# A change to a kernel

A Trainium2 kernel in raw Bass. Each change is traced through the code before it is run; then its result is given, and at the end why.

## The inputs

From the reference program:

~~~python
kernel_name = 'mk_hybrid_d1_jaxref_r4_5c5912'
~~~

The reference program's inputs, by name, type and shape:

~~~text
L0_attn_a_x: float32 [8, 512, 256]
L0_attn_a_W_in: float32 [1024, 256]
L0_attn_a_conv_w: float32 [512, 4]
L0_attn_a_conv_b: float32 [512]
L0_attn_a_W_x: float32 [96, 512]
L0_attn_a_W_dt: float32 [512, 64]
L0_attn_a_b_dt: float32 [512]
L0_attn_a_A_log: float32 [512, 16]
L0_attn_a_D_param: float32 [512]
L0_attn_a_W_out: float32 [256, 512]
L0_attn_b_Wr: float32 [1024, 256]
L0_attn_b_br: float32 [1024]
L0_attn_b_Wk: float32 [1024, 256]
L0_attn_b_bk: float32 [1024]
L0_attn_b_Wv: float32 [1024, 256]
L0_attn_b_bv: float32 [1024]
L0_attn_b_Wo: float32 [256, 1024]
L0_attn_b_bo: float32 [256]
L0_attn_b_time_decay: float32 [1024]
L0_attn_b_U: float32 [1024]
L0_ffn_w_gate: int32 [768, 256]
L0_ffn_w_up: int32 [768, 256]
L0_ffn_w_down: int32 [256, 768]
~~~

## The kernel

This version passes the check below.

~~~python
import numpy as np
import concourse.bass as bass
from concourse import mybir
from contextlib import ExitStack
NSEQ, T, C = 8, 512, 256
DIN, NST, TAPS, RANK = 512, 16, 4, 64
HID = 768
ATT = 1024
P = 128
KC, JD, FM, CT, TT = C // P, DIN // P, HID // P, ATT // P, T // P
EPS_LN = 1e-5
EPS = float(np.exp(-1 / 12))
MIX = (EPS / 2.0, EPS + 0.3 / 11, EPS)
LO, HI = -20.0, 10.0
PC = {}
_at = 0
for _n, _w in (("conv_w", JD * TAPS), ("conv_b", JD), ("b_dt", JD), ("A_log", JD * NST), ("D", JD),
               ("br", CT), ("bk", CT), ("bv", CT), ("decay", CT), ("U", CT)):
    PC[_n] = _at
    _at += _w
NPAR = _at
STEPS = JD // 2 * NST
M_HEAD = ([("m_norm", 0)] + [("m_in", m) for m in range(2 * JD)] + [("m_conv", k) for k in range(TAPS)]
          + [("m_xproj", 0)])
M_DT = [("m_dt", j) for j in range(JD)]
M_SCAN = []
for _jp in range(JD // 2):
    M_SCAN += [("m_step", _jp * NST + n) for n in range(NST)] + [("m_gate", _jp)]
M_POST = [("m_post", 0)]
FFN1 = [("r_norm", 0)] + [("r_up", m) for m in range(FM)] + [("r_down", h) for h in range(2)]
MIXING = [("r_norm", 1), ("r_mix", 0)]
RECEPT = [("r_recept", c) for c in range(CT)]
KV = [("r_kv", c) for c in range(CT)] + [("r_kvlast", 0)] + [("r_wo", h) for h in range(2)]
FFN2 = [("r_norm", 2)] + [("r_up", FM + m) for m in range(FM)] + [("r_down", 2 + h) for h in range(2)]
WEIGHT = {"m_norm": 3, "m_in": 2, "m_conv": 2.5, "m_xproj": 6, "m_dt": 3, "m_step": 3.2, "m_gate": 2.5,
          "r_norm": 3, "r_up": 3.4, "r_down": 5, "r_mix": 5, "r_recept": 1.7, "r_kv": 8, "r_kvlast": 2, "r_wo": 7}
def merged(a, b):
    ta, tb = (sum(WEIGHT[k] for k, _ in x) for x in (a, b))
    out, i, j, da, db = [], 0, 0, 0.0, 0.0
    while i < len(a) or j < len(b):
        if j == len(b) or (i < len(a) and da / ta <= db / tb):
            da += WEIGHT[a[i][0]]
            out.append(a[i])
            i += 1
        else:
            db += WEIGHT[b[j][0]]
            out.append(b[j])
            j += 1
    return out
MAMBA = M_HEAD + M_DT + M_SCAN + M_POST
REST = FFN1 + MIXING + RECEPT + KV + FFN2
BOTH = (merged(FFN1, M_HEAD) + merged(MIXING, M_DT) + merged(RECEPT + KV + FFN2, M_SCAN) + M_POST)
def gate_banks():
    uses, n = {}, 0
    for unit, i in REST:
        if unit == "r_up":
            uses[i] = n
        n += {"r_norm": KC, "r_up": 1, "r_recept": 1, "r_kv": 2}.get(unit, 0)
    return uses
GATE_BANK = gate_banks()
class Signal:
    def __init__(self, sem, per, first=0):
        self.sem, self.per, self.first = sem, per, first
def at(signal, seq, count):
    return seq * signal.per + (signal.first + count)
def hybrid_block(nc, x, w_in, w_x, w_dt, w_out, w_gate, w_up, w_down, w_r, w_k, w_v, w_o, b_o, params,
                 ident_in, steps_left, out):
    f32, bf16, i32 = mybir.dt.float32, mybir.dt.bfloat16, mybir.dt.int32
    ALU, ACT = mybir.AluOpType, mybir.ActivationFunctionType
    x_v = x.rearrange("s (t p) c -> s p t c", p=P)
    out_v = out.rearrange("s (t p) c -> s p t c", p=P)
    with ExitStack() as ctx:
        def sb(name, shape, dt=f32):
            return ctx.enter_context(nc.sbuf_tensor(name, shape, dt))
        def bank(name):
            return ctx.enter_context(nc.psum_tensor(name, [P, T], f32))
        def signal(name, per, first=0):
            return Signal(ctx.enter_context(nc.semaphore(name)), per, first)
        win = sb("win", [P, KC, 2 * DIN])
        wx_dt = sb("wx_dt", [P, JD, RANK])
        wx_bc = sb("wx_bc", [P, JD, 3, 2 * NST])
        wdt = sb("wdt", [RANK, DIN])
        wout = sb("wout", [P, JD, C])
        wgate = sb("wgate", [P, KC, HID])
        wup = sb("wup", [P, KC, HID])
        wdown = sb("wdown", [P, FM, C])
        wr, wk, wv = (sb(n, [P, KC, ATT]) for n in ("wr", "wk", "wv"))
        wo = sb("wo", [P, CT, C])
        bo = sb("bo", [1, C])
        par = sb("par", [P, NPAR])
        neg_a = sb("neg_a", [P, JD * NST])
        neg_w = sb("neg_w", [P, CT])
        ubk = sb("ubk", [P, CT])
        half_br = sb("half_br", [P, CT])
        ident = sb("ident", [P, P])
        select = sb("select", [3 * 2 * NST, 2 * NST, P], bf16)
        t_left = sb("t_left", [P, T])
        ones = sb("ones", [P, P])
        minus_half = sb("minus_half", [P, TT])
        xin = sb("xin", [P, TT, C])
        xnT = sb("xnT", [P, KC, T])
        xs = sb("xs", [P, JD, T + TAPS - 1])
        xc = sb("xc", [P, JD, T])
        sz = sb("sz", [P, JD, T])
        dtx = sb("dtx", [P, JD, T])
        u1 = sb("u1", [P, 2, T])
        dtr = sb("dtr", [RANK, T])
        bcf = u1[0:3 * 2 * NST, 0, :]
        bc3 = sb("bc3", [3 * 2 * NST, T], bf16)
        b_all = sb("b_all", [P, 2, T])
        decay = sb("decay", [P, 4, T])
        bu = sb("bu", [P, 2, T])
        h = sb("h", [P, 3, T])
        hc = sb("hc", [P, 2, T])
        dt = xs[:, :, TAPS - 1:]
        xr = sb("xr", [P, TT, C])
        xT = sb("xT", [P, KC, T + 2])
        mix = sb("mix", [P, 3, KC, T])
        hf = mix[:, :, :, :].rearrange("p a k t -> p (a k) t")
        yr = sb("yr", [P, CT, T])
        kv = sb("kv", [P, 4, T])
        ek, vv, eu, ev = (kv[:, i, :] for i in range(4))
        xnr = kv[:, 0:2, :].rearrange("p a (t c) -> p (a t) c", c=C)
        xout = kv[:, 2:4, :].rearrange("p a (t c) -> p (a t) c", c=C)
        sums = sb("sums", [P, 2, T + 1])
        sg = sums[:, :, 1:]
        num, den, rec = (sb(n, [P, T]) for n in ("num", "den", "rec"))
        stats = {f: sb(f + "_stats", [P, TT, 6]) for f in "mr"}
        moments = {f: sb(f + "_moments", [P, TT, 2]) for f in "mr"}
        var_eps = {f: sb(f + "_var_eps", [P, TT]) for f in "mr"}
        rstd = {f: sb(f + "_rstd", [P, TT]) for f in "mr"}
        ps_m = bank("ps_m")
        ps_c = [bank(f"ps_c{i}") for i in range(2)]
        ps_y = [bank(f"ps_y{i}") for i in range(2)]
        ps_r = [bank(f"ps_r{i}") for i in range(2)]
        ps_v = bank("ps_v")
        weights_in = signal("weights_in", 0)
        par_in = signal("par_in", 0)
        ffn_in = signal("ffn_in", 0)
        pool_const = signal("pool_const", 0)
        setup_act = signal("setup_act", 0)
        setup_dve = signal("setup_dve", 0)
        carried = signal("carried", 0)
        x_loaded = signal("x_loaded", 32)
        out_stored = signal("out_stored", 16, first=16)
        n_stats = {"m": signal("m_stat", TT), "r": signal("r_stat", 3 * TT)}
        n_moments = {"m": signal("m_mom", TT), "r": signal("r_mom", 3 * TT)}
        n_var = {"m": signal("m_var", 1), "r": signal("r_var", 3)}
        n_rstd = {"m": signal("m_rstd_done", 1), "r": signal("r_rstd_done", 3)}
        n_normed = {"m": signal("m_normed", 1), "r": signal("r_normed", 3)}
        n_turned = {"m": signal("m_turned", KC), "r": signal("r_turned", 3 * KC)}
        m_full = signal("m_full", KC + 2 * JD + 2 + JD + STEPS)
        xs_ready = signal("xs_ready", JD)
        sz_ready = signal("sz_ready", JD)
        conv_tap = signal("conv_tap", JD * TAPS)
        xc_ready = signal("xc_ready", JD)
        dtr_ready = signal("dtr_ready", 1)
        bcf_ready = signal("bcf_ready", 1)
        bc_split = signal("bc_split", 5)
        sp_abs = signal("sp_abs", JD)
        sp_relu = signal("sp_relu", JD)
        sp_exp = signal("sp_exp", JD)
        sp_u = signal("sp_u", JD)
        sp_rest = signal("sp_rest", JD)
        sp_sum = signal("sp_sum", JD)
        sp_ln = signal("sp_ln", JD)
        dt_ready = signal("dt_ready", JD)
        dtx_ready = signal("dtx_ready", JD)
        b_ready = signal("b_ready", STEPS)
        decay_ready = signal("decay_ready", 2 * STEPS)
        bu_ready = signal("bu_ready", 2 * STEPS)
        scanned = signal("scanned", 2 * STEPS)
        hc_ready = signal("hc_ready", 2 * STEPS)
        y_added = signal("y_added", 2 * STEPS)
        c_full = signal("c_full", STEPS + 2)
        y_read = signal("y_read", JD)
        gated = signal("gated", JD)
        m_done = signal("m_done", 2)
        r_full = signal("r_full", 3 * KC + 2 * FM + 3 * CT)
        v_full = signal("v_full", 2 * FM + 6)
        v_read = signal("v_read", 2 * FM + 6)
        sg_ready = signal("sg_ready", 2 * FM)
        gate_read = signal("gate_read", FM)
        mix_scaled = signal("mix_scaled", 3 * KC)
        mix_ready = signal("mix_ready", 3 * KC)
        recept_ready = signal("recept_ready", CT)
        kb_ready = signal("kb_ready", CT)
        eu_ready = signal("eu_ready", CT)
        vv_ready = signal("vv_ready", CT)
        k_decayed = signal("k_decayed", CT)
        k_clipped = signal("k_clipped", CT)
        e_ready = signal("e_ready", CT)
        eu_clipped = signal("eu_clipped", CT)
        ev_ready = signal("ev_ready", CT)
        euv_ready = signal("euv_ready", CT)
        den_ready = signal("den_ready", CT)
        e_summed = signal("e_summed", CT)
        ev_summed = signal("ev_summed", CT)
        num_ready = signal("num_ready", CT)
        ln_ready = signal("ln_ready", CT)
        rec_ready = signal("rec_ready", CT)
        newton = signal("newton", 3 * CT)
        wkv_ready = signal("wkv_ready", CT)
        def col(name, i):
            return par[:, PC[name] + i:PC[name] + i + 1]
        def channel_tile(s):
            return 2 * (s // (2 * NST)) + s % 2
        def sequences(engine, run):
            run(MAMBA, 0, None)
            with engine.Fori(0, NSEQ - 1) as b:
                run(BOTH, b + 1, b)
            run(REST, None, NSEQ - 1)
        block = ctx.enter_context(nc.Block())
        @block.sync
        def _(sp):
            sp.sem_inc(out_stored.sem, 16)
            sp.dma_start(xin[:, :, :], x_v[0]).then_inc(x_loaded.sem, 16)
            sp.dma_start(par[:, :], params).then_inc(par_in.sem, 16)
            kp = "(k p) n -> p k n"
            sp.dma_start(ident[:, :], ident_in).then_inc(par_in.sem, 16)
            for dst, src in ((win[:, :, :], w_in.rearrange(kp, p=P)),
                             (wx_dt[:, :, :], w_x[:, 0:RANK].rearrange(kp, p=P)),
                             (wx_bc[:, :, 0, :], w_x[:, RANK:].rearrange(kp, p=P)),
                             (wx_bc[:, :, 1, :], w_x[:, RANK:].rearrange(kp, p=P)),
                             (wx_bc[:, :, 2, :], w_x[:, RANK:].rearrange(kp, p=P)),
                             (wdt[:, :], w_dt),
                             (wout[:, :, :], w_out.rearrange(kp, p=P)),
                             (wr[:, :, :], w_r.rearrange(kp, p=P)),
                             (wk[:, :, :], w_k.rearrange(kp, p=P)),
                             (wv[:, :, :], w_v.rearrange(kp, p=P)),
                             (wo[:, :, :], w_o.rearrange(kp, p=P)),
                             (bo[:, :], b_o)):
                sp.dma_start(dst, src).then_inc(weights_in.sem, 16)
            for dst, src in ((wgate, w_gate), (wup, w_up), (wdown, w_down)):
                sp.dma_start(dst[:, :, :].bitcast(i32), src.rearrange(kp, p=P)).then_inc(ffn_in.sem, 16)
            sp.dma_start(t_left[:, :], steps_left.to_broadcast([P, T])).then_inc(ffn_in.sem, 16)
            def reload(m):
                sp.wait_ge(n_turned["m"].sem, at(n_turned["m"], m, KC))
                sp.dma_start(xin[:, :, :], x_v[m]).then_inc(x_loaded.sem, 16)
            reload(0)
            with sp.Fori(0, NSEQ - 1) as b:
                sp.wait_ge(m_done.sem, at(m_done, b, 2))
                sp.dma_start(xin[:, :, :], x_v[b + 1]).then_inc(x_loaded.sem, 16)
                reload(b + 1)
                sp.wait_ge(v_read.sem, at(v_read, b, v_read.per))
                sp.dma_start(out_v[b], xout).then_inc(out_stored.sem, 16)
            sp.wait_ge(v_read.sem, at(v_read, NSEQ - 1, v_read.per))
            sp.dma_start(out_v[NSEQ - 1], xout).then_inc(out_stored.sem, 16)
            sp.wait_ge(out_stored.sem, at(out_stored, NSEQ - 1, 16))
        @block.gpsimd
        def _(pool):
            pool.memset(select[:, :, :], 0.0).then_inc(pool_const.sem, 1)
            pool.memset(minus_half[:, :], -0.5).then_inc(pool_const.sem, 1)
            pool.memset(ones[:, :], 1.0).then_inc(pool_const.sem, 1)
            pool.memset(xs[:, :, 0:TAPS - 1], 0.0).then_inc(pool_const.sem, 1)
            pool.memset(xT[:, :, 0:1], 0.0).then_inc(pool_const.sem, 1)
            pool.memset(xT[:, :, T + 1:T + 2], 0.0).then_inc(pool_const.sem, 1)
            pool.memset(sums[:, :, 0:1], 0.0).then_inc(pool_const.sem, 1)
            pool.wait_ge(pool_const.sem, 7)
            for part in range(3):
                rows = select[2 * NST * part:2 * NST * (part + 1), :, :]
                pool.affine_select(out=rows, in_=rows, compare_op=ALU.not_equal, fill=1.0, base=0,
                                   pattern=[[-1, 2 * NST], [0, P]], channel_multiplier=1)\
                    .then_inc(pool_const.sem, 1)
            pool.wait_ge(pool_const.sem, 10)
            def norm(f, seq, i):
                pool.wait_ge(n_var[f].sem, at(n_var[f], seq, i + 1))
                pool.tensor_tensor(rstd[f][:, :], var_eps[f][:, :], minus_half[:, :], ALU.pow)\
                    .then_inc(n_rstd[f].sem, 1)
            def run(units, m, r):
                for unit, i in units:
                    if unit == "m_norm":
                        norm("m", m, 0)
                    elif unit == "r_norm":
                        norm("r", r, i)
                    elif unit == "m_dt":
                        pool.wait_ge(dt_ready.sem, at(dt_ready, m, i + 1))
                        pool.tensor_tensor(dtx[:, i, :], dt[:, i, :], xc[:, i, :], ALU.mult)\
                            .then_inc(dtx_ready.sem, 1)
                    elif unit == "m_step":
                        pool.wait_ge(b_ready.sem, at(b_ready, m, i + 1))
                        if i == 0:
                            pool.wait_ge(dtx_ready.sem, at(dtx_ready, m, JD))
                        for s in (2 * i, 2 * i + 1):
                            if s >= 2:
                                pool.wait_ge(scanned.sem, at(scanned, m, s - 1))
                            pool.tensor_tensor(bu[:, s % 2, :], dtx[:, channel_tile(s), :], b_all[:, i % 2, :],
                                               ALU.mult).then_inc(bu_ready.sem, 1)
                    elif unit == "r_mix":
                        pool.wait_ge(n_turned["r"].sem, at(n_turned["r"], r, 2 * KC))
                        pool.sem_inc(carried.sem, 1)
                        for q in range(3):
                            for k in range(KC):
                                pool.tensor_scalar(mix[:, q, k, :], xT[:, k, 0:T], MIX[q], 1.0, ALU.mult, ALU.mult)\
                                    .then_inc(mix_scaled.sem, 1)
                    elif unit == "r_kv":
                        pool.wait_ge(eu_ready.sem, at(eu_ready, r, i + 1))
                        pool.sem_inc(carried.sem, 1)
                        pool.tensor_scalar(eu, eu, float(np.exp(np.float32(HI))), float(np.exp(np.float32(LO))),
                                           ALU.min, ALU.max).then_inc(eu_clipped.sem, 1)
                        pool.wait_ge(vv_ready.sem, at(vv_ready, r, i + 1))
                        pool.wait_ge(eu_clipped.sem, at(eu_clipped, r, i + 1))
                        if i:
                            pool.wait_ge(wkv_ready.sem, at(wkv_ready, r, i))
                        pool.tensor_tensor(num[:, :], eu, vv, ALU.mult).then_inc(euv_ready.sem, 1)
                        pool.wait_ge(e_ready.sem, at(e_ready, r, i + 1))
                        pool.tensor_tensor(ev, ek, vv, ALU.mult).then_inc(ev_ready.sem, 1)
                        pool.wait_ge(e_summed.sem, at(e_summed, r, i + 1))
                        pool.tensor_tensor(den[:, :], sums[:, 0, 0:T], eu, ALU.add).then_inc(den_ready.sem, 1)
            sequences(pool, run)
        @block.scalar
        def _(act):
            act.wait_ge(par_in.sem, 32)
            a0 = PC["A_log"]
            act.activation(neg_a[:, :], par[:, a0:a0 + JD * NST], ACT.Exp).then_inc(setup_act.sem, 1)
            act.wait_ge(pool_const.sem, 7)
            act.wait_ge(setup_dve.sem, 7)
            def turned(f, seq, i, src, full, first, dst):
                for k in range(KC):
                    act.wait_ge(full.sem, at(full, seq, first + k + 1))
                    act.copy(dst[k], src[k][:, :]).then_inc(n_turned[f].sem, 1)
            def reciprocal(r, c):
                act.wait_ge(den_ready.sem, at(den_ready, r, c + 1))
                act.activation(rec[:, :], den[:, :], ACT.Ln).then_inc(ln_ready.sem, 1)
                act.wait_ge(ln_ready.sem, at(ln_ready, r, c + 1))
                act.activation(rec[:, :], rec[:, :], ACT.Exp, scale=-1.0).then_inc(rec_ready.sem, 1)
            def run(units, m, r):
                mf, rf = [0], [0]
                def from_m():
                    mf[0] += 1
                    act.wait_ge(m_full.sem, at(m_full, m, mf[0]))
                    return ps_m
                def from_r():
                    rf[0] += 1
                    act.wait_ge(r_full.sem, at(r_full, r, rf[0]))
                    return ps_r[(rf[0] - 1) % 2]
                for unit, i in units:
                    if unit == "m_norm":
                        for k in range(KC):
                            src = from_m()
                            act.copy(xnT[:, k, :], src[:, :]).then_inc(n_turned["m"].sem, 1)
                    elif unit == "m_in":
                        src = from_m()
                        if i < JD:
                            act.copy(xs[:, i, TAPS - 1:], src[:, :]).then_inc(xs_ready.sem, 1)
                        else:
                            act.activation(sz[:, i - JD, :], src[:, :], ACT.Silu).then_inc(sz_ready.sem, 1)
                    elif unit == "m_xproj":
                        for j in range(JD):
                            act.wait_ge(conv_tap.sem, at(conv_tap, m, JD * (TAPS - 1) + j + 1))
                            act.activation(xc[:, j, :], xc[:, j, :], ACT.Silu).then_inc(xc_ready.sem, 1)
                        src = from_m()
                        act.copy(dtr[:, :], src[0:RANK, :]).then_inc(dtr_ready.sem, 1)
                        src = from_m()
                        act.copy(bcf[:, :], src[0:6 * NST, :]).then_inc(bcf_ready.sem, 1)
                    elif unit == "m_dt":
                        if i == 0:
                            act.preload_act_table_set("natural_log_exp_and_others")
                        src, bias = from_m(), col("b_dt", i)
                        act.activation(dtx[:, i, :], src[:, :], ACT.Abs, bias=bias).then_inc(sp_abs.sem, 1)
                        act.activation(dt[:, i, :], src[:, :], ACT.Relu, bias=bias).then_inc(sp_relu.sem, 1)
                        act.wait_ge(sp_abs.sem, at(sp_abs, m, i + 1))
                        act.activation(dtx[:, i, :], dtx[:, i, :], ACT.Exp, scale=-1.0).then_inc(sp_exp.sem, 1)
                        act.wait_ge(sp_rest.sem, at(sp_rest, m, i + 1))
                        act.activation(u1[:, i % 2, :], u1[:, i % 2, :], ACT.Ln).then_inc(sp_ln.sem, 1)
                    elif unit == "m_step":
                        if i >= 2:
                            act.wait_ge(bu_ready.sem, at(bu_ready, m, 2 * i - 2))
                        src = from_m()
                        act.copy(b_all[:, i % 2, :], src[:, :]).then_inc(b_ready.sem, 1)
                        if i == 0:
                            act.wait_ge(dt_ready.sem, at(dt_ready, m, JD))
                        for s in (2 * i, 2 * i + 1):
                            j, n = channel_tile(s), i % NST
                            if s >= 4:
                                act.wait_ge(scanned.sem, at(scanned, m, s - 3))
                            act.activation(decay[:, s % 4, :], dt[:, j, :], ACT.Exp,
                                           scale=neg_a[:, j * NST + n:j * NST + n + 1]).then_inc(decay_ready.sem, 1)
                    elif unit == "r_norm":
                        for k in range(KC):
                            src = from_r()
                            act.copy(xT[:, k, 1:T + 1], src[:, :]).then_inc(n_turned["r"].sem, 1)
                    elif unit == "r_up":
                        src = from_r()
                        if i % FM >= 2:
                            act.wait_ge(v_read.sem, at(v_read, r, i - 1 + (4 if i >= FM else 0)))
                        if i < FM:
                            act.activation(sg[:, i % 2, :], src[:, :], ACT.Silu).then_inc(sg_ready.sem, 1)
                        else:
                            act.activation(sg[:, i % 2, :], src[:, :], ACT.Tanh, scale=0.5).then_inc(sg_ready.sem, 1)
                    elif unit == "r_recept":
                        src = from_r()
                        act.activation(yr[:, i, :], src[:, :], ACT.Tanh, bias=half_br[:, i:i + 1], scale=0.5)\
                            .then_inc(recept_ready.sem, 1)
                    elif unit == "r_kv":
                        if i == 0:
                            act.preload_act_table_set("natural_log_exp_and_others")
                        src = from_r()
                        if i:
                            act.wait_ge(e_summed.sem, at(e_summed, r, i))
                            act.wait_ge(den_ready.sem, at(den_ready, r, i))
                        else:
                            act.wait_ge(out_stored.sem, at(out_stored, r, 0))
                        act.activation(ek, src[:, :], ACT.Identity, bias=col("bk", i)).then_inc(kb_ready.sem, 1)
                        act.activation(eu, src[:, :], ACT.Exp, bias=ubk[:, i:i + 1]).then_inc(eu_ready.sem, 1)
                        src = from_r()
                        act.activation(vv, src[:, :], ACT.Identity, bias=col("bv", i)).then_inc(vv_ready.sem, 1)
                        if i:
                            reciprocal(r, i - 1)
                        act.wait_ge(k_clipped.sem, at(k_clipped, r, i + 1))
                        act.activation(ek, ek, ACT.Exp).then_inc(e_ready.sem, 1)
                    elif unit == "r_kvlast":
                        reciprocal(r, CT - 1)
            sequences(act, run)
        @block.vector
        def _(dve):
            dve.wait_ge(par_in.sem, 32)
            d0, k0, q0 = PC["decay"], PC["bk"], PC["U"]
            dve.tensor_scalar(neg_w[:, :], par[:, d0:d0 + CT], 0.0, -1.0, ALU.max, ALU.mult)\
                .then_inc(setup_dve.sem, 1)
            dve.tensor_tensor(ubk[:, :], par[:, q0:q0 + CT], par[:, k0:k0 + CT], ALU.add).then_inc(setup_dve.sem, 1)
            r0 = PC["br"]
            dve.tensor_scalar(half_br[:, :], par[:, r0:r0 + CT], 0.5, None, ALU.mult).then_inc(setup_dve.sem, 1)
            dve.wait_ge(setup_act.sem, 1)
            dve.tensor_scalar(neg_a[:, :], neg_a[:, :], -1.0, None, ALU.mult).then_inc(setup_dve.sem, 1)
            dve.wait_ge(ffn_in.sem, 64)
            for w in (wgate, wup, wdown):
                dve.tensor_scalar(w[:, :, :], w[:, :, :].bitcast(i32), float(np.float32(1.0 / 127.0)), None, ALU.mult)\
                    .then_inc(setup_dve.sem, 1)
            dve.wait_ge(pool_const.sem, 7)
            def norm(f, seq, i, src, dst):
                for t in range(TT):
                    dve.bn_stats(stats[f][:, t, :], src[:, t, :]).then_inc(n_stats[f].sem, 1)
                for t in range(TT):
                    dve.wait_ge(n_stats[f].sem, at(n_stats[f], seq, TT * i + t + 1))
                    dve.sem_inc(carried.sem, 1)
                    dve.bn_aggr(moments[f][:, t, :], stats[f][:, t, :]).then_inc(n_moments[f].sem, 1)
                dve.wait_ge(n_moments[f].sem, at(n_moments[f], seq, TT * (i + 1)))
                dve.tensor_scalar(var_eps[f][:, :], moments[f][:, :, 1], EPS_LN, None, ALU.add)\
                    .then_inc(n_var[f].sem, 1)
                dve.wait_ge(n_rstd[f].sem, at(n_rstd[f], seq, i + 1))
                for t in range(TT):
                    last = dve.tensor_scalar(dst[:, t, :], src[:, t, :], moments[f][:, t, 0:1], rstd[f][:, t:t + 1],
                                             ALU.subtract, ALU.mult)
                last.then_inc(n_normed[f].sem, 1)
            def times_c(m, s):
                dve.wait_ge(scanned.sem, at(scanned, m, s + 1))
                dve.wait_ge(c_full.sem, at(c_full, m, s // 2 + 1))
                if s >= 2:
                    dve.wait_ge(y_added.sem, at(y_added, m, s - 1))
                dve.tensor_tensor(hc[:, s % 2, :], h[:, s % 3, :], ps_c[s // 2 % 2][:, :], ALU.mult)\
                    .then_inc(hc_ready.sem, 1)
            def weighted(r, c):
                dve.wait_ge(rec_ready.sem, at(rec_ready, r, c + 1))
                dve.tensor_tensor(den[:, :], den[:, :], rec[:, :], ALU.mult).then_inc(newton.sem, 1)
                dve.wait_ge(newton.sem, at(newton, r, 3 * c + 1))
                dve.scalar_tensor_tensor(den[:, :], den[:, :], 2.0, rec[:, :], ALU.subtract, ALU.mult)\
                    .then_inc(newton.sem, 1)
                dve.wait_ge(num_ready.sem, at(num_ready, r, c + 1))
                dve.wait_ge(newton.sem, at(newton, r, 3 * c + 2))
                dve.scalar_tensor_tensor(num[:, :], den[:, :], -0.5, num[:, :], ALU.mult, ALU.mult)\
                    .then_inc(newton.sem, 1)
                dve.wait_ge(recept_ready.sem, at(recept_ready, r, c + 1))
                dve.wait_ge(newton.sem, at(newton, r, 3 * c + 3))
                dve.scalar_tensor_tensor(yr[:, c, :], yr[:, c, :], 1.0, num[:, :], ALU.add, ALU.mult)\
                    .then_inc(wkv_ready.sem, 1)
            def run(units, m, r):
                vf = [0]
                def from_v():
                    vf[0] += 1
                    dve.wait_ge(v_full.sem, at(v_full, r, vf[0]))
                def add_residual(half, dst):
                    from_v()
                    dve.tensor_tensor(dst[:, 2 * half:2 * half + 2, :].rearrange("p t c -> p (t c)"), ps_v[:, :],
                                      xr[:, 2 * half:2 * half + 2, :].rearrange("p t c -> p (t c)"), ALU.add)\
                        .then_inc(v_read.sem, 1)
                for unit, i in units:
                    if unit == "m_norm":
                        dve.wait_ge(x_loaded.sem, at(x_loaded, m, 16))
                        norm("m", m, 0, xin, xin)
                    elif unit == "m_conv":
                        for j in range(JD):
                            if i == 0:
                                dve.wait_ge(xs_ready.sem, at(xs_ready, m, j + 1))
                                dve.tensor_scalar(xc[:, j, :], xs[:, j, 0:T], col("conv_w", TAPS * j), col("conv_b", j),
                                                  ALU.mult, ALU.add).then_inc(conv_tap.sem, 1)
                            else:
                                dve.wait_ge(conv_tap.sem, at(conv_tap, m, JD * (i - 1) + j + 1))
                                dve.scalar_tensor_tensor(xc[:, j, :], xs[:, j, i:i + T], col("conv_w", TAPS * j + i),
                                                         xc[:, j, :], ALU.mult, ALU.add).then_inc(conv_tap.sem, 1)
                    elif unit == "m_xproj":
                        n2, n4, n6 = 2 * NST, 4 * NST, 6 * NST
                        dve.wait_ge(bcf_ready.sem, at(bcf_ready, m, 1))
                        dve.tensor_copy(bc3[:, :], bcf[:, :]).then_inc(bc_split.sem, 1)
                        dve.wait_ge(bc_split.sem, at(bc_split, m, 1))
                        dve.tensor_tensor(bcf[:, :], bcf[:, :], bc3[:, :], ALU.subtract).then_inc(bc_split.sem, 1)
                        dve.wait_ge(bc_split.sem, at(bc_split, m, 2))
                        dve.tensor_copy(bc3[n2:n4, :], bcf[n2:n4, :]).then_inc(bc_split.sem, 1)
                        dve.tensor_copy(bc3[n4:n6, :], bcf[n4:n6, :]).then_inc(bc_split.sem, 1)
                        dve.wait_ge(bc_split.sem, at(bc_split, m, 4))
                        dve.tensor_tensor(bc3[n4:n6, :], bcf[n4:n6, :], bc3[n4:n6, :], ALU.subtract)\
                            .then_inc(bc_split.sem, 1)
                    elif unit == "m_dt":
                        u = u1[:, i % 2, :]
                        if i == 0:
                            dve.wait_ge(bc_split.sem, at(bc_split, m, 5))
                        dve.wait_ge(sp_exp.sem, at(sp_exp, m, i + 1))
                        dve.tensor_scalar(u, dtx[:, i, :], 1.0, None, ALU.add).then_inc(sp_u.sem, 1)
                        dve.wait_ge(sp_u.sem, at(sp_u, m, i + 1))
                        dve.scalar_tensor_tensor(dtx[:, i, :], u, 1.0, dtx[:, i, :], ALU.subtract, ALU.subtract)\
                            .then_inc(sp_rest.sem, 1)
                        dve.wait_ge(sp_rest.sem, at(sp_rest, m, i + 1))
                        dve.wait_ge(sp_ln.sem, at(sp_ln, m, i + 1))
                        dve.tensor_tensor(u, u, dtx[:, i, :], ALU.subtract).then_inc(sp_sum.sem, 1)
                        dve.wait_ge(sp_sum.sem, at(sp_sum, m, i + 1))
                        dve.wait_ge(sp_relu.sem, at(sp_relu, m, i + 1))
                        dve.tensor_tensor(dt[:, i, :], dt[:, i, :], u, ALU.add).then_inc(dt_ready.sem, 1)
                    elif unit == "m_step":
                        for s in (2 * i, 2 * i + 1):
                            dve.wait_ge(decay_ready.sem, at(decay_ready, m, s + 1))
                            dve.wait_ge(bu_ready.sem, at(bu_ready, m, s + 1))
                            if s >= 3:
                                dve.wait_ge(hc_ready.sem, at(hc_ready, m, s - 2))
                            dve.tensor_tensor_scan(h[:, s % 3, :], decay[:, s % 4, :], bu[:, s % 2, :], 0.0,
                                                   ALU.mult, ALU.add).then_inc(scanned.sem, 1)
                            if s % (2 * NST):
                                times_c(m, s - 1)
                    elif unit == "m_gate":
                        times_c(m, 2 * NST * (i + 1) - 1)
                        for j in (2 * i, 2 * i + 1):
                            dve.wait_ge(y_added.sem, at(y_added, m, 2 * NST * (i + 1) - 1 + j % 2))
                            dve.scalar_tensor_tensor(dtx[:, j, :], xc[:, j, :], col("D", j), ps_y[j % 2][:, :],
                                                     ALU.mult, ALU.add).then_inc(y_read.sem, 1)
                        for j in (2 * i, 2 * i + 1):
                            dve.wait_ge(sz_ready.sem, at(sz_ready, m, j + 1))
                            dve.wait_ge(y_read.sem, at(y_read, m, j + 1))
                            dve.tensor_tensor(dtx[:, j, :], dtx[:, j, :], sz[:, j, :], ALU.mult)\
                                .then_inc(gated.sem, 1)
                    elif unit == "m_post":
                        dve.wait_ge(x_loaded.sem, at(x_loaded, m, 32))
                        for half in range(2):
                            part = slice(2 * half, 2 * half + 2)
                            dve.wait_ge(c_full.sem, at(c_full, m, STEPS + half + 1))
                            dve.tensor_tensor(xr[:, part, :].rearrange("p t c -> p (t c)"), ps_c[half][:, :],
                                              xin[:, part, :].rearrange("p t c -> p (t c)"), ALU.add)\
                                .then_inc(m_done.sem, 1)
                    elif unit == "r_norm":
                        if i == 0:
                            dve.wait_ge(m_done.sem, at(m_done, r, 2))
                        else:
                            dve.wait_ge(v_read.sem, at(v_read, r, vf[0]))
                        norm("r", r, i, xr, xnr)
                    elif unit == "r_up":
                        dve.wait_ge(sg_ready.sem, at(sg_ready, r, i + 1))
                        if i < FM:
                            from_v()
                            dve.tensor_tensor(hf[:, i, :], ps_v[:, :], sg[:, i % 2, :], ALU.mult)\
                                .then_inc(v_read.sem, 1)
                        else:
                            gate = ps_r[GATE_BANK[i] % 2]
                            dve.scalar_tensor_tensor(sg[:, i % 2, :], sg[:, i % 2, :], 1.0, gate[:, :],
                                                     ALU.add, ALU.mult).then_inc(gate_read.sem, 1)
                            dve.wait_ge(gate_read.sem, at(gate_read, r, i - FM + 1))
                            from_v()
                            dve.scalar_tensor_tensor(hf[:, i - FM, :], sg[:, i % 2, :], 0.5, ps_v[:, :],
                                                     ALU.mult, ALU.mult).then_inc(v_read.sem, 1)
                    elif unit == "r_down":
                        add_residual(i % 2, xr if i < 2 else xout)
                    elif unit == "r_wo":
                        add_residual(i, xr)
                    elif unit == "r_mix":
                        for q in range(3):
                            for k in range(KC):
                                dve.wait_ge(mix_scaled.sem, at(mix_scaled, r, KC * q + k + 1))
                                dve.scalar_tensor_tensor(mix[:, q, k, :], xT[:, k, 2:T + 2], 1.0 - MIX[q],
                                                         mix[:, q, k, :], ALU.mult, ALU.add)\
                                    .then_inc(mix_ready.sem, 1)
                    elif unit == "r_kv":
                        dve.wait_ge(kb_ready.sem, at(kb_ready, r, i + 1))
                        dve.scalar_tensor_tensor(ek, t_left[:, :], neg_w[:, i:i + 1], ek, ALU.mult, ALU.add)\
                            .then_inc(k_decayed.sem, 1)
                        dve.wait_ge(k_decayed.sem, at(k_decayed, r, i + 1))
                        dve.tensor_scalar(ek, ek, LO, HI, ALU.max, ALU.min).then_inc(k_clipped.sem, 1)
                        if i:
                            weighted(r, i - 1)
                        dve.wait_ge(e_ready.sem, at(e_ready, r, i + 1))
                        if i:
                            dve.wait_ge(den_ready.sem, at(den_ready, r, i))
                        dve.tensor_tensor_scan(sums[:, 0, 1:], ones[:, 0:1].to_broadcast([P, T]), ek, 0.0, ALU.mult, ALU.add)\
                            .then_inc(e_summed.sem, 1)
                        dve.wait_ge(ev_ready.sem, at(ev_ready, r, i + 1))
                        dve.tensor_tensor_scan(sums[:, 1, 1:], ones[:, 0:1].to_broadcast([P, T]), ev, 0.0, ALU.mult, ALU.add)\
                            .then_inc(ev_summed.sem, 1)
                        dve.wait_ge(ev_summed.sem, at(ev_summed, r, i + 1))
                        dve.wait_ge(euv_ready.sem, at(euv_ready, r, i + 1))
                        dve.tensor_tensor(num[:, :], sums[:, 1, 0:T], num[:, :], ALU.add).then_inc(num_ready.sem, 1)
                    elif unit == "r_kvlast":
                        weighted(r, CT - 1)
            sequences(dve, run)
        @block.tensor
        def _(pe):
            pe.wait_ge(par_in.sem, 32)
            pe.wait_ge(weights_in.sem, 12 * 16)
            pe.wait_ge(pool_const.sem, 10)
            pe.wait_ge(setup_dve.sem, 7)
            def turn(src, k, dst, full):
                for t in range(TT):
                    last = pe.transpose(dst[:, P * t:P * (t + 1)], src[:, t, P * k:P * (k + 1)], ident[:, :])
                last.then_inc(full.sem, 1)
            def project(dst, pairs, full):
                for n, (lhs, rhs) in enumerate(pairs):
                    last = pe.matmul(dst, lhs, rhs, start=n == 0, stop=n == len(pairs) - 1)
                last.then_inc(full.sem, 1)
            def to_tokens(dst, half, acts, weights, tiles, full, bias):
                for t in (2 * half, 2 * half + 1):
                    d = dst[:, C * (t % 2):C * (t % 2 + 1)]
                    if bias:
                        pe.matmul(d, ones[0:1, 0:P], bo[:, :], start=True, stop=False)
                    for k in range(tiles):
                        last = pe.matmul(d, acts[:, k, P * t:P * (t + 1)], weights[:, k, :],
                                         start=k == 0 and not bias, stop=k == tiles - 1)
                last.then_inc(full.sem, 1)
            def run(units, m, r):
                m_freed, r_freed, v_uses = [], [], [0]
                def to_m(freed, count):
                    if m_freed:
                        pe.wait_ge(m_freed[-1][0].sem, at(m_freed[-1][0], m, m_freed[-1][1]))
                    m_freed.append((freed, count))
                    return ps_m
                def to_r(freed, count):
                    if len(r_freed) >= 2:
                        pe.wait_ge(r_freed[-2][0].sem, at(r_freed[-2][0], r, r_freed[-2][1]))
                    r_freed.append((freed, count))
                    return ps_r[(len(r_freed) - 1) % 2]
                def to_v():
                    if v_uses[0]:
                        pe.wait_ge(v_read.sem, at(v_read, r, v_uses[0]))
                    v_uses[0] += 1
                    return ps_v
                def spread(i):
                    n = i % NST
                    pe.matmul(to_m(b_ready, i + 1)[:, :], select[:, n, :], bc3[:, :], start=True, stop=True)\
                        .then_inc(m_full.sem, 1)
                    if i >= 2:
                        pe.wait_ge(hc_ready.sem, at(hc_ready, m, 2 * i - 2))
                    pe.matmul(ps_c[i % 2][:, :], select[:, NST + n, :], bc3[:, :], start=True, stop=True)\
                        .then_inc(c_full.sem, 1)
                def add_y(s):
                    n = s // 2 % NST
                    if n == 0 and s >= 2 * NST:
                        pe.wait_ge(y_read.sem, at(y_read, m, channel_tile(s) - 1))
                    pe.wait_ge(hc_ready.sem, at(hc_ready, m, s + 1))
                    pe.matmul(ps_y[s % 2][:, :], ident[:, :], hc[:, s % 2, :], start=n == 0, stop=n == NST - 1)\
                        .then_inc(y_added.sem, 1)
                for unit, i in units:
                    if unit == "m_norm":
                        pe.wait_ge(n_normed["m"].sem, at(n_normed["m"], m, 1))
                        for k in range(KC):
                            turn(xin, k, to_m(n_turned["m"], k + 1), m_full)
                    elif unit == "m_in":
                        if i == 0:
                            pe.wait_ge(n_turned["m"].sem, at(n_turned["m"], m, KC))
                        dst = to_m(xs_ready, i + 1) if i < JD else to_m(sz_ready, i - JD + 1)
                        project(dst[:, :], [(win[:, k, P * i:P * (i + 1)], xnT[:, k, :]) for k in range(KC)], m_full)
                    elif unit == "m_xproj":
                        pe.wait_ge(xc_ready.sem, at(xc_ready, m, JD))
                        project(to_m(dtr_ready, 1)[0:RANK, :],
                                [(wx_dt[:, j, :], xc[:, j, :]) for j in range(JD)], m_full)
                        project(to_m(bcf_ready, 1)[0:6 * NST, :],
                                [(wx_bc[:, j, :, :].rearrange("p a b -> p (a b)"), xc[:, j, :]) for j in range(JD)],
                                m_full)
                    elif unit == "m_dt":
                        if i == 0:
                            pe.wait_ge(dtr_ready.sem, at(dtr_ready, m, 1))
                        project(to_m(sp_relu, i + 1)[:, :], [(wdt[:, P * i:P * (i + 1)], dtr[:, :])], m_full)
                    elif unit == "m_step":
                        if i == 0:
                            pe.wait_ge(bc_split.sem, at(bc_split, m, 5))
                            spread(0)
                        if i + 1 < STEPS:
                            spread(i + 1)
                        if i % NST:
                            add_y(2 * i - 2)
                            add_y(2 * i - 1)
                    elif unit == "m_gate":
                        add_y(2 * NST * (i + 1) - 2)
                        add_y(2 * NST * (i + 1) - 1)
                    elif unit == "m_post":
                        pe.wait_ge(gated.sem, at(gated, m, JD))
                        for half in range(2):
                            to_tokens(ps_c[half], half, dtx, wout, JD, c_full, False)
                    elif unit == "r_norm":
                        pe.wait_ge(n_normed["r"].sem, at(n_normed["r"], r, i + 1))
                        for k in range(KC):
                            turn(xnr, k, to_r(n_turned["r"], KC * i + k + 1), r_full)
                    elif unit == "r_up":
                        if i % FM == 0:
                            pe.wait_ge(n_turned["r"].sem, at(n_turned["r"], r, KC if i == 0 else 3 * KC))
                        f = i % FM
                        project((to_r(sg_ready, i + 1) if i < FM else to_r(gate_read, i - FM + 1))[:, :],
                                [(wgate[:, k, P * f:P * (f + 1)], xT[:, k, 1:T + 1]) for k in range(KC)], r_full)
                        project(to_v()[:, :],
                                [(wup[:, k, P * f:P * (f + 1)], xT[:, k, 1:T + 1]) for k in range(KC)], v_full)
                    elif unit == "r_down":
                        to_tokens(to_v(), i % 2, hf, wdown, FM, v_full, False)
                    elif unit == "r_recept":
                        if i == 0:
                            pe.wait_ge(mix_ready.sem, at(mix_ready, r, KC))
                        project(to_r(recept_ready, i + 1)[:, :],
                                [(wr[:, k, P * i:P * (i + 1)], mix[:, 0, k, :]) for k in range(KC)], r_full)
                    elif unit == "r_kv":
                        if i == 0:
                            pe.wait_ge(mix_ready.sem, at(mix_ready, r, 3 * KC))
                        project(to_r(eu_ready, i + 1)[:, :],
                                [(wk[:, k, P * i:P * (i + 1)], mix[:, 1, k, :]) for k in range(KC)], r_full)
                        project(to_r(vv_ready, i + 1)[:, :],
                                [(wv[:, k, P * i:P * (i + 1)], mix[:, 2, k, :]) for k in range(KC)], r_full)
                    elif unit == "r_wo":
                        if i == 0:
                            pe.wait_ge(wkv_ready.sem, at(wkv_ready, r, CT))
                        to_tokens(to_v(), i, yr, wo, CT, v_full, True)
            sequences(pe, run)
def kernel(**inputs):
    import concourse.bacc as bacc
    from concourse.bass_utils import run_bass_kernel_spmd
    a = {k.replace("L0_attn_", "").replace("L0_", ""): np.asarray(v) for k, v in inputs.items()}
    def tiles(v, n):
        return v.reshape(n, P, -1).transpose(1, 0, 2).reshape(P, -1)
    params = np.concatenate([tiles(a["a_conv_w"], JD), tiles(a["a_conv_b"], JD), tiles(a["a_b_dt"], JD),
                             tiles(a["a_A_log"], JD), tiles(a["a_D_param"], JD), tiles(a["b_br"], CT),
                             tiles(a["b_bk"], CT), tiles(a["b_bv"], CT), tiles(a["b_time_decay"], CT),
                             tiles(a["b_U"], CT)], axis=1)
    arrays = {"x": a["a_x"], "w_in": a["a_W_in"].T, "w_x": a["a_W_x"].T, "w_dt": a["a_W_dt"].T,
              "w_out": a["a_W_out"].T, "w_gate": a["ffn_w_gate"].T, "w_up": a["ffn_w_up"].T,
              "w_down": a["ffn_w_down"].T, "w_r": a["b_Wr"].T, "w_k": a["b_Wk"].T, "w_v": a["b_Wv"].T,
              "w_o": a["b_Wo"].T, "b_o": a["b_bo"].reshape(1, C), "params": params,
              "ident": np.eye(P, dtype=np.float32),
              "steps_left": np.arange(T - 1, -1, -1, dtype=np.float32).reshape(1, T)}
    arrays = {k: np.ascontiguousarray(v) for k, v in arrays.items()}
    nc = bacc.Bacc("TRN2", target_bir_lowering=False, num_devices=1)
    args = [nc.dram_tensor(f"{k}_dram", v.shape, mybir.dt.from_np(v.dtype), kind="ExternalInput").ap()
            for k, v in arrays.items()]
    out = nc.dram_tensor("out_dram", (NSEQ, T, C), mybir.dt.float32, kind="ExternalOutput").ap()
    hybrid_block(nc, *args, out)
    r = run_bass_kernel_spmd(nc, [{f"{k}_dram": v for k, v in arrays.items()}], core_ids=[0])
    return r.results[0]["out_dram"]
~~~

## The check

Each version is built for the chip and then run in the instruction-level simulator with its race detector on. The run must end, and the outputs must be finite and agree with the reference within bounds. A version can fail by a data race, a semaphore race, a deadlock, NaN or inf, wrong values, a read of memory that it has not written, or a refusal by the build. The simulator fills memory that was never written with NaN and refuses most reads of bytes that still belong to an earlier tile.

## Change 1, to the kernel above

~~~diff
--- before.py
+++ after.py
@@ -98,20 +98,20 @@
         ones = sb("ones", [P, P])
         minus_half = sb("minus_half", [P, TT])
         xin = sb("xin", [P, TT, C])
-        xnT = sb("xnT", [P, KC, T])
         xs = sb("xs", [P, JD, T + TAPS - 1])
         xc = sb("xc", [P, JD, T])
         sz = sb("sz", [P, JD, T])
         dtx = sb("dtx", [P, JD, T])
         u1 = sb("u1", [P, 2, T])
-        dtr = sb("dtr", [RANK, T])
         bcf = u1[0:3 * 2 * NST, 0, :]
         bc3 = sb("bc3", [3 * 2 * NST, T], bf16)
-        b_all = sb("b_all", [P, 2, T])
+        b_all = sb("b_all", [P, 3, T])
         decay = sb("decay", [P, 4, T])
+        xnT = decay[:, 0:KC, :]
+        dtr = b_all[0:RANK, 0, :]
         bu = sb("bu", [P, 2, T])
         h = sb("h", [P, 3, T])
-        hc = sb("hc", [P, 2, T])
+        hc = sb("hc", [P, 4, T])
         dt = xs[:, :, TAPS - 1:]
         xr = sb("xr", [P, TT, C])
         xT = sb("xT", [P, KC, T + 2])
@@ -284,7 +284,7 @@
                         for s in (2 * i, 2 * i + 1):
                             if s >= 2:
                                 pool.wait_ge(scanned.sem, at(scanned, m, s - 1))
-                            pool.tensor_tensor(bu[:, s % 2, :], dtx[:, channel_tile(s), :], b_all[:, i % 2, :],
+                            pool.tensor_tensor(bu[:, s % 2, :], dtx[:, channel_tile(s), :], b_all[:, i % 3, :],
                                                ALU.mult).then_inc(bu_ready.sem, 1)
                     elif unit == "r_mix":
                         pool.wait_ge(n_turned["r"].sem, at(n_turned["r"], r, 2 * KC))
@@ -364,10 +364,10 @@
                         act.wait_ge(sp_rest.sem, at(sp_rest, m, i + 1))
                         act.activation(u1[:, i % 2, :], u1[:, i % 2, :], ACT.Ln).then_inc(sp_ln.sem, 1)
                     elif unit == "m_step":
-                        if i >= 2:
-                            act.wait_ge(bu_ready.sem, at(bu_ready, m, 2 * i - 2))
+                        if i >= 3:
+                            act.wait_ge(bu_ready.sem, at(bu_ready, m, 2 * i - 4))
                         src = from_m()
-                        act.copy(b_all[:, i % 2, :], src[:, :]).then_inc(b_ready.sem, 1)
+                        act.copy(b_all[:, i % 3, :], src[:, :]).then_inc(b_ready.sem, 1)
                         if i == 0:
                             act.wait_ge(dt_ready.sem, at(dt_ready, m, JD))
                         for s in (2 * i, 2 * i + 1):
@@ -446,9 +446,9 @@
             def times_c(m, s):
                 dve.wait_ge(scanned.sem, at(scanned, m, s + 1))
                 dve.wait_ge(c_full.sem, at(c_full, m, s // 2 + 1))
-                if s >= 2:
-                    dve.wait_ge(y_added.sem, at(y_added, m, s - 1))
-                dve.tensor_tensor(hc[:, s % 2, :], h[:, s % 3, :], ps_c[s // 2 % 2][:, :], ALU.mult)\
+                if s >= 4:
+                    dve.wait_ge(y_added.sem, at(y_added, m, s - 3))
+                dve.tensor_tensor(hc[:, s % 4, :], h[:, s % 3, :], ps_c[s // 2 % 2][:, :], ALU.mult)\
                     .then_inc(hc_ready.sem, 1)
             def weighted(r, c):
                 dve.wait_ge(rec_ready.sem, at(rec_ready, r, c + 1))
@@ -637,10 +637,12 @@
                         pe.wait_ge(v_read.sem, at(v_read, r, v_uses[0]))
                     v_uses[0] += 1
                     return ps_v
-                def spread(i):
+                def spread_b(i):
                     n = i % NST
                     pe.matmul(to_m(b_ready, i + 1)[:, :], select[:, n, :], bc3[:, :], start=True, stop=True)\
                         .then_inc(m_full.sem, 1)
+                def spread_c(i):
+                    n = i % NST
                     if i >= 2:
                         pe.wait_ge(hc_ready.sem, at(hc_ready, m, 2 * i - 2))
                     pe.matmul(ps_c[i % 2][:, :], select[:, NST + n, :], bc3[:, :], start=True, stop=True)\
@@ -650,7 +652,7 @@
                     if n == 0 and s >= 2 * NST:
                         pe.wait_ge(y_read.sem, at(y_read, m, channel_tile(s) - 1))
                     pe.wait_ge(hc_ready.sem, at(hc_ready, m, s + 1))
-                    pe.matmul(ps_y[s % 2][:, :], ident[:, :], hc[:, s % 2, :], start=n == 0, stop=n == NST - 1)\
+                    pe.matmul(ps_y[s % 2][:, :], ident[:, :], hc[:, s % 4, :], start=n == 0, stop=n == NST - 1)\
                         .then_inc(y_added.sem, 1)
                 for unit, i in units:
                     if unit == "m_norm":
@@ -676,9 +678,13 @@
                     elif unit == "m_step":
                         if i == 0:
                             pe.wait_ge(bc_split.sem, at(bc_split, m, 5))
-                            spread(0)
+                            spread_b(0)
+                            spread_b(1)
+                            spread_c(0)
+                        if i + 2 < STEPS:
+                            spread_b(i + 2)
                         if i + 1 < STEPS:
-                            spread(i + 1)
+                            spread_c(i + 1)
                         if i % NST:
                             add_y(2 * i - 2)
                             add_y(2 * i - 1)
~~~

### Trace

1. The hunks in order.
   - Buffers: `xnT` becomes `decay[:, 0:KC, :]` and `dtr` becomes `b_all[0:RANK, 0, :]`. `b_all` goes from 2 to 3 slots and `hc` from 2 to 4.
   - Pool `m_step`: the read slot of `b_all` becomes `i % 3`.
   - Act `m_step`: the guard becomes `i >= 3` with `bu_ready` at `2 * i - 4`, and the write slot becomes `i % 3`.
   - `times_c`: the guard becomes `s >= 4` with `y_added` at `s - 3`, and the slot becomes `s % 4`.
   - PE: `spread` is split into `spread_b` (bank `ps_m`, semaphore `m_full`) and `spread_c` (banks `ps_c`, semaphore `c_full`).
   - `add_y`: reads `hc` at `s % 4`.
   - PE `m_step`: step 0 issues b(0), b(1), c(0). Every step i then issues b(i+2) and c(i+1), then its two `add_y`.

2. Space. The old `xnT` is 2*512*4 = 4096 bytes per partition and the old `dtr` is 2048. The additions are 2048 for `b_all` and 4096 for `hc`. The net change is zero, so capacity is unchanged.

3. `xnT` over `decay` slots 0 and 1. Could the act copies in `m_norm` hit decays that a scan still reads? The scans of sequence m-1 end at s = 63, and `times_c` waits `scanned` for each of them. DVE then produces `n_normed`, PE waits it before `turn`, and act waits `m_full`, so the old reads are over. In the other direction, `m_in` matmuls read `xnT`, and act writes `decay[:, 0, :]` at step 0 after `from_m()` for a later `m_full` count. Matmuls complete in program order, as the Trainium skill's TensorE page states, so that count covers the `m_in` reads.

4. `dtr` over `b_all` slot 0, partitions 0 to 63. The write is in `m_xproj`, and the reads are the four `m_dt` matmuls. Act overwrites slot 0 at step 0 after the `m_full` of b(0), which follows those matmuls. The previous sequence's last reader of slot 0 is pool step 30 (30 % 3 = 0). Its `bu_ready` counts 61 and 62 were waited by scans, which precede the next `n_normed`. This closes. The operand starts at partition 0 in SBUF, which is legal for the matmul.

5. `b_all` rotation. At i = 3 slot 0 is rewritten, and its readers were s = 0 and 1. The wait is `bu_ready` >= 2*3-4 = 2, which is exact. At i = 31 the slot is 1, used before by step 28 with s = 56 and 57. The wait is 58, also exact.

6. `hc` rotation. At s = 4 the slot is 0, read by y(0), and the wait is `y_added` >= 1. At s = 63 the slot is 3, read by y(59), and the wait is 60. Across sequences, the second gate waits `y_added` at 32*2-1+1 = 64, so s = 0 to 3 of the next sequence find free slots. `h` keeps its wait `hc_ready` >= s-2.

7. `ps_c` under `spread_c`. c(2) waits `hc_ready` >= 2, which means s = 0 and 1 have read bank 0. This is the former line, unchanged in count.

8. `ps_m` under `spread_b`. `to_m(b_ready, i + 1)` waits on the preceding entry of `m_freed`. For b(0) that is `sp_relu` 4, for b(1) it is `b_ready` >= 1, and for b(2) it is `b_ready` >= 2. So in PE's unit for step 0, PE waits for the copy that act makes in its unit for step 1. In general PE at step i waits for `b_ready` >= i+2, the copy of step i+1. Before the change PE at step i waited only for `b_ready` >= i+1, act's copy of the same step.

9. Does that close within the prologue `run(MAMBA, 0, None)`? Between act's steps i and i+1 stand only decays of s = 2i and 2i+1, which wait `scanned` up to 2i-2. Scan 2i-3 follows `times_c(2i-5)`, needing c(i-3) and y(2i-9), both issued by PE in earlier steps. Act's copy of step i+1 needs `bu_ready` 2i-2, whose last product waits `scanned` 2i-4. At the gate boundary, PE step 15 waits for act's copy of step 16, and act does nothing in `m_gate`. The prologue has no cycle.

10. What about the loop, where act's units are interleaved? The third part of BOTH is `merged(RECEPT + KV + FFN2, M_SCAN)`. The first list weighs 13.6 + 80 + 33.4 = 127.0, and the second 32*3.2 + 5 = 107.4.
    - 0 <= 0 gives `r_recept 0` (1.7/127 = 0.0134).
    - 0.0134 > 0 gives `m_step 0` (3.2/107.4 = 0.0298).
    - 0.0134 <= 0.0298 gives `r_recept 1` (0.0268).
    - 0.0268 <= 0.0298 gives `r_recept 2` (0.0402).
    - 0.0402 > 0.0298 gives `m_step 1`.
    So `r_recept 1` and `r_recept 2` lie between steps 0 and 1.

11. Run the first loop trip, m = 1 and r = 0. PE in `m_step 0` issues b(0), waits `b_ready` for act's step 0 copy, issues b(1) and c(0), then stops in b(2) at `b_ready` >= 32 + 2. Act makes the step 0 copy and, after `dt_ready`, the two decays. Its next unit is `r_recept 1`, where `from_r()` waits `r_full`.

12. Which `r_full` count is that? `r_norm 0` takes 2, six `r_up` take 6, `r_norm 1` takes 2, `r_recept 0` takes 1, so `r_recept 1` waits for 12. Only PE's `project(to_r(recept_ready, i + 1)...)` for i = 1 supplies it, and it stands after `m_step 0` in PE's list. Could any other increment raise `b_ready`? The only one is `act.copy(b_all[:, i % 3, :], ...)`, in order on act's queue behind the receptance wait. PE waits for act's step 1 copy, and act waits for PE's receptance matmul. Nothing breaks the circle.

13. Could TensorE run past the wait? The skill allows its window to pull weight loads ahead, but matmuls stay in program order, so the receptance matmul cannot overtake b(2). The later steps have the same shape wherever units needing `r_full` lie between steps, but execution does not get there.

14. Weighing: the aliases and slot counts close, and no race appears before the loop. The hang arises in the first trip of `Fori` on every schedule, because two in-order streams wait for each other. The forecast is a deadlock between PE at b(2) and act at `r_recept 1`.

Verdict before the run: it deadlocks (chance of passing: 3 in 100).

### Result

The version deadlocked.

~~~text
DeadlockException: Deadlock detected!
simulate(): machine quiescent with 10 timeline(s) still parked — deadlock:
  Core 0: PE waits for ACT, ACT waits for PE.
  The program has branches, so an instruction said to be still to come may never run.
  Core 0: PE is stuck at I-5088 (Matmult, kernel.py:642): b_ready (Sem138) is 33 and must be >= 34. ACT I-1385 (TensorCopy, kernel.py:370) adds 1 on each pass of its loop, and ACT is stuck in that loop at I-1392; 31 more instructions would add to it.
  Core 0: ACT is stuck at I-1392 (Activation, kernel.py:393): r_full (Sem148) is 11 and must be >= 12. PE I-4874 (Matmult, kernel.py:608) adds 1 on each pass of its loop, and PE is stuck in that loop at I-5088; 83 more instructions would add to it.
  Core 0: PL is stuck at I-6068 (FusedRegOps, just before kernel.py:287): b_ready (Sem138) is 33 and must be >= 34. ACT I-1385 (TensorCopy, kernel.py:370) adds 1 on each pass of its loop, and ACT is stuck in that loop at I-1392; 31 more instructions would add to it.
  Core 0: DVE is stuck at I-3160 (EventSemaphore, just before kernel.py:524): decay_ready (Sem139) is 66 and must be >= 67. ACT I-1387 (Activation, kernel.py:377) adds 1 on each pass of its loop, and ACT is stuck in that loop at I-1392; 63 more instructions would add to it.
  Core 0: SP i
~~~

## Trying a fix

Step 12 found it: PE stuck at b_ready 33, needing 34, is b(2); ACT stuck at r_full 11, needing 12, is `r_recept 1`. The message is cut after SP. ACT must copy b(i+1) in step i; thus `spread_b` keeps its lead.

~~~diff
--- before.py
+++ after.py
@@ -365,8 +365,9 @@
                         act.activation(u1[:, i % 2, :], u1[:, i % 2, :], ACT.Ln).then_inc(sp_ln.sem, 1)
                     elif unit == "m_step":
-                        if i >= 3:
-                            act.wait_ge(bu_ready.sem, at(bu_ready, m, 2 * i - 4))
-                        src = from_m()
-                        act.copy(b_all[:, i % 3, :], src[:, :]).then_inc(b_ready.sem, 1)
+                        for ahead in range(i + 1 if i else 0, min(i + 2, STEPS)):
+                            if ahead >= 3:
+                                act.wait_ge(bu_ready.sem, at(bu_ready, m, 2 * ahead - 4))
+                            src = from_m()
+                            act.copy(b_all[:, ahead % 3, :], src[:, :]).then_inc(b_ready.sem, 1)
                         if i == 0:
                             act.wait_ge(dt_ready.sem, at(dt_ready, m, JD))
~~~

PE in step i now waits for `b_ready` i+2, which ACT supplies in its own step i. That copy needs `bu_ready` 2i-2, products of step i-2, so no later unit is needed. Step 0 makes two copies and step 31 none, keeping 32 per sequence. Slot reuse still waits for both readers. Space is unchanged. The main risk is an alias race in the loop, which the hang hid; the counts argue against it. Chance of passing: 92 in 100.

The patched version passed the check.

The run confirms the cause and cures the hang, in the simulator and not on a chip: `b(i+2)` still leads by two, and its wait is met in ACT's same unit. It gives up a little freedom, since the decays of step i queue behind the copy of b(i+1). "ACT must copy b(i+1) in step i" is too strong: an earlier unit on ACT, or a later `spread_b` on PE, would also break the circle.

## Why change 1 failed

The rule comes from the code: two in-order streams hang when each waits on an instruction that stands behind the other's wait. Before the change, the only copy by ACT that `spread(i + 1)` waited for was that of the same step, so no unit of REST could stand between. A chip would likely hang too (not run): the Trainium skill's TensorE page gives ScalarE strict FIFO and keeps matmuls in program order.

The trace in hindsight. The forecast was right, and for the true cause. Steps 10 to 12 decide it, resting on step 8; their weights and counts hold when recounted.

Step 1 is false in "Every step i then issues b(i+2) and c(i+1), then its two `add_y`": `if i % NST` skips the `add_y` at steps 0 and 16, and the guards drop b(i+2) at 30 and 31 and c(i+1) at 31. The finding does not depend on it.

The first run bears out step 9: the prologue ended, since `b_ready` had passed 32. The alias and slot closings in steps 3 to 7 hold against the code, and the patched version, which keeps those aliases and slots, passed with the race detector on.

To carry over. When one engine's work is moved a step ahead inside a schedule that interleaves two unit lists, find where on the other engine the instruction stands that its new wait needs. If it stands in a later unit, look for any wait before it on that engine, such as one in a unit of the other list, that needs an instruction behind the new wait on the waiting engine.
